# Four-tiles-per-word mask packing, a tensor-engine warm-up, and a reordered prologue and store path in the neighbour-decay kernel

A Trainium2 kernel in raw Bass, reviewed for correctness before it was run.

## The reference

~~~python
import numpy as np
import jax
import jax.numpy as jnp
def _softmax(x, axis=-1):
    return jax.nn.softmax(x, axis=axis)
def _gelu(x):
    return jax.nn.gelu(x, approximate=True)
def _silu(x):
    return jax.nn.silu(x)
def _sigmoid(x):
    return jax.nn.sigmoid(x)
def _layernorm(x, axis=-1, eps=1e-5):
    m = jnp.mean(x, axis=axis, keepdims=True)
    v = jnp.var(x, axis=axis, keepdims=True)
    return (x - m) / jnp.sqrt(v + eps)
def _scatter_add(tgt, idx, src, axis=0):
    return tgt.at[idx].add(src)
def _segment_sum(src, seg, n):
    return jax.ops.segment_sum(src, seg, n)
kernel_name = 'mk_adj_preln_d1_adj_64_8ca4f5'
def setup_inputs(seed: int = 0):
    np.random.seed(seed)
    _w = jnp.asarray
    def _rec_inputs():
        import jax
        import jax.numpy as jnp
        _gk = jax.random.key(seed)
        x = -9.806e-05 + 1 * jax.random.normal(jax.random.fold_in(_gk, 1), (4096, 64), jnp.float32)
        _a = jax.random.bernoulli(jax.random.fold_in(_gk, 2), 0.0078125, (4096, 4096))
        _af = _a.astype(jnp.float32)
        adj = _af
        return x, adj
    x, adj = _rec_inputs()
    def _L0_gnn_setup():
        import jax, jax.numpy as jnp
        import numpy as np
        N, D_IN, D_OUT = (8192, 64, 64)
        MAX_NEIGH = 100
        DECAY = 0.5
        key = jax.random.key(seed)
        k1, k2, k3, k4 = jax.random.split(key, 4)
        stdv = 1.0 / np.sqrt(D_OUT)
        inputs = {'input': jax.random.normal(k1, (N, D_IN), dtype=jnp.float32), 'adj': jax.random.randint(k2, (N, N), 0, 2).astype(jnp.float32), 'weight': jax.random.uniform(k3, (D_IN, D_OUT), minval=-stdv, maxval=stdv, dtype=jnp.float32), 'bias': jax.random.uniform(k4, (D_OUT,), minval=-stdv, maxval=stdv, dtype=jnp.float32)}
        return inputs
    _L0_gnn_all = _L0_gnn_setup()
    _L0_gnn_in = {k: v for k, v in _L0_gnn_all.items() if k in ('weight', 'bias', )}
    del _L0_gnn_all
    return {
        "x": x,
        "adj": adj,
        "L0_gnn_weight": _L0_gnn_in["weight"],
        "L0_gnn_bias": _L0_gnn_in["bias"],
    }
def reference(x, adj, L0_gnn_weight, L0_gnn_bias):
    import jax
    import jax.numpy as jnp
    def _L0_gnn_ref(input, adj, weight, bias):
        import jax, jax.numpy as jnp
        import numpy as np
        N, D_IN, D_OUT = (8192, 64, 64)
        MAX_NEIGH = 100
        DECAY = 0.5
        support = input @ weight
        mask = (adj != 0).astype(support.dtype)
        rank = jnp.cumsum(mask, axis=1)
        deg = rank[:, -1:]
        k = jnp.minimum(deg, float(MAX_NEIGH))
        pos = rank - (deg - k)
        w = mask * jnp.where(pos > 0, DECAY ** (k - pos), 0.0)
        out = w @ support + bias
        return out
    h = jnp.maximum(_layernorm(x, axis=-1), 0.0)
    x = x + _L0_gnn_ref(h, adj, L0_gnn_weight, L0_gnn_bias)
    return x
_drawn_inputs = setup_inputs
def setup_inputs(seed=0):
    import zlib
    import numpy as np
    out = dict(_drawn_inputs(seed))
    spreads = {}
    factors = {}
    for name, (base, spread) in spreads.items():
        noise = np.random.default_rng([zlib.crc32(name.encode()), seed]).standard_normal(out[name].shape)
        drawn = base * np.exp(spread * noise) if base else spread * noise
        out[name] = jnp.asarray(drawn.astype(out[name].dtype))
    for name, factor in factors.items():
        out[name] = (out[name] * factor).astype(out[name].dtype)
    return out
~~~

## The kernel before

This version passed the check below.

~~~python
from contextlib import ExitStack
import concourse.bass as bass
from concourse import mybir
ALU = mybir.AluOpType
ACT = mybir.ActivationFunctionType
AX = mybir.AxisListType
F32 = mybir.dt.float32
F16 = mybir.dt.float16
BF16 = mybir.dt.bfloat16
FP8 = mybir.dt.float8e4
I16 = mybir.dt.int16
I32 = mybir.dt.int32
U32 = mybir.dt.uint32
P = 128
MAX_NEIGH = 100
EXP_ONE = 128
BF16_BIAS = 127
BIAS = MAX_NEIGH * EXP_ONE
SET_BIT = 0x40
SET = 2.0
PAIR_BITS = 0x40404040
DROP = 16384
EPS = 1e-5
HALF_BITS = 11
SUP_BITS = 10
OUT_BITS = BF16_BIAS - MAX_NEIGH
LN_BOUND_FLOOR = 2.0 ** -100
def neighbour_decay_kernel(nc, x, adj, weight, bias, out):
    N, D = x.shape
    TILES = N // P
    CH = 2
    CT = 4
    ROWS = CT * P
    EB = 4
    COLS = EB * P
    UNITS = N // COLS
    GROUPS = N // (CH * ROWS)
    RING = 4
    QT = 8
    QUARTS = TILES // QT
    assert D == 64 and TILES == 32 and UNITS == 8 and UNITS % RING == 0
    adj_v = adj.rearrange("(g h t p) j -> g h p t j", h=CH, t=CT, p=P)
    x_v = x.rearrange("(s p t) d -> p s t d", p=P, t=CT)
    out_v = out.rearrange("(g h p t) d -> g h p t d", h=CH, t=CT, p=P)
    bias_v = bias.rearrange("(a d) -> a d", a=1)
    with ExitStack() as ctx:
        def sb(name, shape, dt):
            return ctx.enter_context(nc.sbuf_tensor(name, shape, dt))
        def psum(name):
            return ctx.enter_context(nc.psum_tensor(name, [P, 512], F32))
        def sem(name):
            return ctx.enter_context(nc.semaphore(name))
        adj_ring = sb("adj_ring", [P, RING, CH, CT, COLS], F32)
        mask = sb("mask", [P, 2, CH, CT, COLS], FP8)
        packed = sb("packed", [P, 2, CH, CT // 2, P], U32)
        mask_t = sb("mask_t", [P, 2, CH, ROWS, EB], FP8)
        wts = sb("wts", [P, CH, 2 * EB, ROWS], I16)
        acc_sb = sb("acc_sb", [P, CH, ROWS], F32)
        ident = sb("ident", [P, P], F32)
        ones = sb("ones", [P, P], F32)
        this_block = sb("this_block", [P, P], BF16)
        to_left = sb("to_left", [P, P], BF16)
        unscale = sb("unscale", [P, D], F32)
        xs = sb("xs", [P, TILES, D], F32)
        bias_sb = sb("bias_sb", [P, D], F32)
        out_sb = sb("out_sb", [P, TILES, D], F32)
        cen = sb("cen", [P, TILES, D], F32)
        sq = sb("sq", [P, TILES, D], F32)
        row_sum = sb("row_sum", [P, TILES], F32)
        mean = sb("mean", [P, TILES], F32)
        sq_sum = sb("sq_sum", [P, TILES], F32)
        var = sb("var", [P, TILES], F32)
        std = sb("std", [P, TILES], F32)
        rstd0 = sb("rstd0", [P, TILES], F32)
        nw1 = sb("nw1", [P, TILES], F32)
        nw2 = sb("nw2", [P, TILES], F32)
        nw3 = sb("nw3", [P, TILES], F32)
        rstd = sb("rstd", [P, TILES], F32)
        h_sb = sb("h_sb", [P, TILES, D], F32)
        h_t = sb("h_t", [D, TILES * P], F32)
        w_sb = sb("w_sb", [D, D], F32)
        w_abs = sb("w_abs", [D, D], F32)
        w_sc = sb("w_sc", [D, D], F32)
        bound = sb("bound", [P, D], F32)
        pow2 = sb("pow2", [P, D], F32)
        inv2 = sb("inv2", [D, D], F32)
        rest = sb("rest", [P, TILES, D], F32)
        support = sb("support", [P, TILES, 2, D], F16)
        words_ps = [psum(f"words_ps{i}") for i in range(2)]
        count_ps = [psum(f"count_ps{h}") for h in range(CH)]
        acc_ps = [psum(f"acc_ps{h}") for h in range(CH)]
        rows_ps = [psum(f"rows_ps{h}") for h in range(CH)]
        load_done = [[sem(f"load_done{r}_{h}") for h in range(CH)] for r in range(RING)]
        x_loaded = [sem(f"x_loaded{n}") for n in range(QUARTS)]
        w_loaded = sem("w_loaded")
        bias_loaded = sem("bias_loaded")
        pool_step = sem("pool_step")
        ident_set = sem("ident_set")
        count_mats_set = sem("count_mats_set")
        unscale_set = sem("unscale_set")
        ones_set = sem("ones_set")
        x_bias_set = sem("x_bias_set")
        mean_set = sem("mean_set")
        centred = sem("centred")
        squared = sem("squared")
        var_set = sem("var_set")
        std_set = sem("std_set")
        rstd0_set = sem("rstd0_set")
        h_set = sem("h_set")
        w_abs_set = sem("w_abs_set")
        bound_ready = sem("bound_ready")
        w_scaled = sem("w_scaled")
        unscale_ready = sem("unscale_ready")
        h_turned = sem("h_turned")
        h_t_set = sem("h_t_set")
        support_ready = sem("support_ready")
        high_set = sem("high_set")
        rest_set = sem("rest_set")
        support_set = sem("support_set")
        dve_step = sem("dve_step")
        mask_ready = [sem(f"mask_ready{h}") for h in range(CH)]
        packed_ready = sem("packed_ready")
        words_ready = sem("words_ready")
        mask_t_ready = sem("mask_t_ready")
        count_ready = [sem(f"count_ready{h}") for h in range(CH)]
        wts_ready = [sem(f"wts_ready{h}") for h in range(CH)]
        product_done = [sem(f"product_done{h}") for h in range(CH)]
        acc_copied = [sem(f"acc_copied{h}") for h in range(CH)]
        rows_ready = [sem(f"rows_ready{h}") for h in range(CH)]
        out_ready = [sem(f"out_ready{h}") for h in range(CH)]
        out_stored = [sem(f"out_stored{h}") for h in range(CH)]
        def wait_apart(eng, s, value):
            eng.wait_ge(s, value)
            if not isinstance(value, int):
                eng.sem_inc(waits_carried, 1)
        def quart(t, n):
            return t[:, QT * (QUARTS - 1 - n):QT * (QUARTS - n)]
        waits_carried = sem("waits_carried")
        block = ctx.enter_context(nc.Block())
        @block.sync
        def _(sp):
            def load(g, c, again):
                for h in range(CH):
                    if again:
                        wait_apart(sp, mask_ready[h], UNITS * g + c - RING + 1)
                    j0 = N - COLS * (c + 1)
                    sp.dma_start(adj_ring[:, c % RING, h], adj_v[g, h, :, :, j0:j0 + COLS])\
                      .then_inc(load_done[c % RING][h], 16)
            for c in range(UNITS):
                if c < QUARTS:
                    t0 = QT * (QUARTS - 1 - c)
                    sp.dma_start(xs[:, t0:t0 + QT].rearrange("p (s t) d -> p s t d", t=CT),
                                 x_v[:, t0 // CT:(t0 + QT) // CT]).then_inc(x_loaded[c], 16)
                load(0, c, c >= RING)
            with sp.Fori(1, GROUPS) as g:
                for c in range(UNITS):
                    load(g, c, True)
        @block.gpsimd
        def _(pool):
            steps = [0]
            def then_next(ins):
                steps[0] += 1
                ins.then_inc(pool_step, 1)
                pool.wait_ge(pool_step, steps[0])
            def fill_where(t, keep, base, step, cm, fill):
                return nc.gpsimd.affine_select(out=t, in_=t, compare_op=keep, fill=fill, base=base,
                                               pattern=[[step, t.shape[1]]], channel_multiplier=cm)
            then_next(nc.gpsimd.memset(ident[:], 0.0))
            fill_where(ident[:], ALU.not_equal, 0, -1, 1, 1.0).then_inc(ident_set, 1)
            then_next(nc.gpsimd.memset(this_block[:], 0.0))
            then_next(fill_where(this_block[:], ALU.is_ge, 0, 1, -1, -EXP_ONE / SET))
            then_next(fill_where(this_block[:], ALU.not_equal, 0, 1, -1, DROP / SET))
            then_next(nc.gpsimd.memset(to_left[:], -EXP_ONE / SET))
            then_next(fill_where(to_left[:], ALU.is_ge, 0, 1, -1, 0.0))
            fill_where(to_left[:], ALU.not_equal, 0, 1, -1, -(EXP_ONE + DROP) / SET).then_inc(count_mats_set, 1)
            nc.gpsimd.memset(ones[:], 1.0).then_inc(ones_set, 1)
            then_next(nc.gpsimd.memset(unscale[:], 0.0))
            then_next(fill_where(unscale[:], ALU.not_equal, 0, -1, 1, 2.0 ** (OUT_BITS - SUP_BITS)))
            fill_where(unscale[:], ALU.not_equal, -D, -1, 1,
                       2.0 ** (OUT_BITS - SUP_BITS - HALF_BITS)).then_inc(unscale_set, 1)
            def centre(n):
                pool.wait_ge(x_loaded[n], 16)
                pool.wait_ge(mean_set, n + 1)
                nc.gpsimd.tensor_tensor(quart(cen, n), quart(xs, n),
                                        quart(mean, n).unsqueeze(2).broadcast_to([P, QT, D]),
                                        ALU.subtract).then_inc(centred, 1)
            def normalise(n):
                pool.wait_ge(rstd0_set, n + 1)
                then_next(nc.gpsimd.tensor_tensor(quart(nw1, n), quart(rstd0, n), quart(rstd0, n), ALU.mult))
                pool.wait_ge(var_set, n + 1)
                then_next(nc.gpsimd.tensor_tensor(quart(nw2, n), quart(nw1, n), quart(var, n), ALU.mult))
                then_next(nc.gpsimd.tensor_scalar(quart(nw3, n), quart(nw2, n), -0.5, 1.5, ALU.mult, ALU.add))
                then_next(nc.gpsimd.tensor_tensor(quart(rstd, n), quart(rstd0, n), quart(nw3, n), ALU.mult))
                nc.gpsimd.tensor_tensor(quart(h_sb, n), quart(cen, n),
                                        quart(rstd, n).unsqueeze(2).broadcast_to([P, QT, D]),
                                        ALU.mult).then_inc(h_set, 1)
            for n in range(QUARTS):
                centre(n)
                normalise(n)
            pool.wait_ge(bias_loaded, 16)
            nc.gpsimd.tensor_tensor(out_sb[:], xs[:], bias_sb[:].unsqueeze(1).broadcast_to([P, TILES, D]),
                                    ALU.add).then_inc(x_bias_set, 1)
            for g in range(GROUPS):
                for h in range(CH):
                    pool.wait_ge(out_ready[h], g + 1)
                    t0 = CH * CT * g + CT * h
                    pool.dma_start(out_v[g, h], out_sb[:, t0:t0 + CT]).then_inc(out_stored[h], 16)
            for h in range(CH):
                pool.wait_ge(out_stored[h], 16 * GROUPS)
        @block.scalar
        def _(act):
            def weights(g, c, k):
                for h in range(CH):
                    act.wait_ge(count_ready[h], EB * (UNITS * g + c) + k + 1)
                    nc.scalar.activation(wts[:, h, EB * (c % 2) + k, :], count_ps[h][:], ACT.Relu,
                                         bias=float(BIAS - DROP)).then_inc(wts_ready[h], 1)
            def square(n):
                act.wait_ge(centred, n + 1)
                nc.scalar.activation(quart(sq, n), quart(cen, n), ACT.Square).then_inc(squared, 1)
            def root(n):
                act.wait_ge(var_set, n + 1)
                nc.scalar.activation(quart(std, n), quart(var, n), ACT.Sqrt).then_inc(std_set, 1)
            def copy_h_t(n):
                act.wait_ge(h_turned, n + 1)
                c0 = P * QT * (QUARTS - 1 - n)
                dst = h_t[:, c0:c0 + P * QT].rearrange("d (s p a b) -> d b s a p", s=QT // CT, p=P, a=2)
                for b in range(2):
                    src = rows_ps[0][b * D:(b + 1) * D, :].rearrange("d (s a p) -> d s a p", s=QT // CT, a=2)
                    nc.scalar.activation(dst[:, b], src, ACT.Relu).then_inc(h_t_set, 1)
            def high_half(n):
                act.wait_ge(support_ready, n + 1)
                nc.scalar.activation(quart(support, n)[:, :, 0, :], rows_ps[1][:].rearrange("p (t d) -> p t d", d=D),
                                     ACT.Copy).then_inc(high_set, 1)
            def low_half(n):
                act.wait_ge(rest_set, n + 1)
                nc.scalar.activation(quart(support, n)[:, :, 1, :], quart(rest, n), ACT.Copy,
                                     scale=float(2 ** HALF_BITS)).then_inc(support_set, 1)
            act.dma_start(w_sb[:], weight).then_inc(w_loaded, 16)
            act.dma_start(bias_sb[:], bias_v.broadcast_to([P, D])).then_inc(bias_loaded, 16)
            act.preload_act_table(ACT.Sqrt)
            act.wait_ge(w_loaded, 16)
            nc.scalar.activation(w_abs[:], w_sb[:], ACT.Abs).then_inc(w_abs_set, 1)
            square(0)
            root(0)
            copy_h_t(0)
            high_half(0)
            for c in range(UNITS + 1):
                new, turned, made = (c + 2) // 2, (c + 1) // 2, c // 2
                for k in range(EB):
                    weights(0, c, k)
                    if c % 2 and turned < QUARTS and k == 2:
                        copy_h_t(turned)
                    if c % 2 == 0 and new < QUARTS and k in (1, 2):
                        (square, root)[k - 1](new)
                    if c % 2 == 0 and 0 < made < QUARTS and k == 0:
                        high_half(made)
                    if c % 2 == 0 and made < QUARTS and k == (0 if c == 0 else 3):
                        low_half(made)
            with act.Fori(1, GROUPS - 1) as g:
                for c in range(1, UNITS + 1):
                    for k in range(EB):
                        weights(g, c, k)
            for c in range(1, UNITS):
                for k in range(EB):
                    weights(GROUPS - 1, c, k)
            act.wait_ge(rows_ready[1], GROUPS - 1)
            act.wait_ge(product_done[1], TILES * GROUPS)
            nc.scalar.activation(acc_sb[:, 1], acc_ps[1][:], ACT.Copy).then_inc(acc_copied[1], 1)
        @block.vector
        def _(dve):
            steps = [0]
            def then_next(ins):
                steps[0] += 1
                ins.then_inc(dve_step, 1)
                dve.wait_ge(dve_step, steps[0])
            def make_mask(g, c, h):
                wait_apart(dve, load_done[c % RING][h], 16 * ((UNITS // RING) * g + c // RING + 1))
                src = adj_ring[:, c % RING, h].rearrange("p t (e q) -> p t e q", e=EB)
                dst = mask[:, c % 2, h].rearrange("p t (q e) -> p t e q", e=EB)
                nc.vector.tensor_scalar(dst, src, 0.0, SET, ALU.not_equal, ALU.mult, saturate=False)\
                  .then_inc(mask_ready[h], 1)
            def pack(g, c):
                u = UNITS * g + c
                for h in range(CH):
                    dve.wait_ge(mask_ready[h], u + 1)
                if not (g is 0 and c < 2):
                    dve.wait_ge(words_ready, u - 1)
                tiles = mask[:, c % 2].rearrange("p h (a b) n -> p (h a) b n", b=2).bitcast(U32)
                nc.vector.scalar_tensor_tensor(out=packed[:, c % 2].rearrange("p h a q -> p (h a) q"),
                                               in0=tiles[:, :, 1], scalar=1, in1=tiles[:, :, 0],
                                               op0=ALU.logical_shift_right, op1=ALU.bitwise_or)\
                  .then_inc(packed_ready, 1)
            def unpack(g, c):
                dve.wait_ge(words_ready, UNITS * g + c + 1)
                words = words_ps[c % 2][:].bitcast(U32).rearrange("p (m i) -> p m i", i=P)
                tiles = mask_t[:, c % 2].rearrange("p h (a b i) e -> p (h a) b (i e)", a=CT // 2, b=2).bitcast(U32)
                for b in range(2):
                    nc.vector.tensor_scalar(tiles[:, :, b], words, b, PAIR_BITS, ALU.logical_shift_left,
                                            ALU.bitwise_and).then_inc(mask_t_ready, 1)
            def copy_sums(g, chains):
                for h in chains:
                    dve.wait_ge(product_done[h], TILES * (g + 1))
                    nc.vector.tensor_copy(acc_sb[:, h], acc_ps[h][:]).then_inc(acc_copied[h], 1)
            def add_rows(g):
                for h in range(CH):
                    dve.wait_ge(rows_ready[h], g + 1)
                    rows = rows_ps[h][:, 0:CT * D].rearrange("p (t d) -> p t d", t=CT)
                    place = out_sb[:, bass.ds(CH * CT * g + CT * h, CT), :]
                    nc.vector.tensor_tensor(place, rows, place, ALU.add).then_inc(out_ready[h], 1)
            def means(n):
                dve.wait_ge(x_loaded[n], 16)
                then_next(nc.vector.tensor_reduce(quart(row_sum, n), quart(xs, n), AX.X, ALU.add))
                nc.vector.tensor_scalar(quart(mean, n), quart(row_sum, n), 1.0 / D, None, ALU.mult)\
                  .then_inc(mean_set, 1)
            def variances(n):
                dve.wait_ge(squared, n + 1)
                then_next(nc.vector.tensor_reduce(quart(sq_sum, n), quart(sq, n), AX.X, ALU.add))
                nc.vector.tensor_scalar(quart(var, n), quart(sq_sum, n), 1.0 / D, EPS, ALU.mult, ALU.add)\
                  .then_inc(var_set, 1)
            def reciprocals(n):
                dve.wait_ge(std_set, n + 1)
                nc.vector.reciprocal(quart(rstd0, n), quart(std, n)).then_inc(rstd0_set, 1)
            def leave_rest(n):
                dve.wait_ge(high_set, n + 1)
                nc.vector.tensor_tensor(quart(rest, n), rows_ps[1][:].rearrange("p (t d) -> p t d", d=D),
                                        quart(support, n)[:, :, 0, :], ALU.subtract).then_inc(rest_set, 1)
            def scales():
                dve.wait_ge(w_loaded, 16)
                dve.wait_ge(bound_ready, 1)
                then_next(nc.vector.tensor_scalar(bound[:], rows_ps[1][:, 0:D], LN_BOUND_FLOOR, None, ALU.max))
                then_next(nc.vector.tensor_scalar(pow2[:].bitcast(I32), bound[:].bitcast(I32), 0x7F800000, None,
                                                  ALU.bitwise_and))
                then_next(nc.vector.reciprocal(inv2[:], pow2[0:D]))
                nc.vector.scalar_tensor_tensor(out=w_sc[:], in0=w_sb[:], scalar=float(2 ** SUP_BITS), in1=inv2[:],
                                               op0=ALU.mult, op1=ALU.mult).then_inc(w_scaled, 1)
                dve.wait_ge(unscale_set, 1)
                nc.vector.tensor_tensor(unscale[:], unscale[:], pow2[:], ALU.mult).then_inc(unscale_ready, 1)
            def stage(g, c, first=False):
                new, made = (c + 2) // 2, c // 2
                entering = first and c % 2 == 0 and new < QUARTS
                last = g is GROUPS - 1
                if entering:
                    means(new)
                if not (last and c + 2 >= UNITS):
                    make_mask(g, c + 2, 0)
                if entering:
                    variances(new)
                if not (last and c + 1 >= UNITS):
                    unpack(g, c + 1)
                if first and c % 2 == 0 and 0 < made < QUARTS:
                    leave_rest(made)
                if entering:
                    reciprocals(new)
                if c == UNITS:
                    copy_sums(g, range(CH))
                if not (last and c + 2 >= UNITS):
                    make_mask(g, c + 2, 1)
                    pack(g, c + 2)
                if c == 1 and not first:
                    add_rows(g - 1)
            means(0)
            make_mask(0, 0, 0)
            variances(0)
            reciprocals(0)
            scales()
            make_mask(0, 0, 1)
            pack(0, 0)
            unpack(0, 0)
            leave_rest(0)
            for h in range(CH):
                make_mask(0, 1, h)
            pack(0, 1)
            for c in range(UNITS):
                stage(0, c, True)
            dve.wait_ge(x_bias_set, 1)
            stage(0, UNITS, True)
            with dve.Fori(1, GROUPS - 1) as g:
                for c in range(1, UNITS + 1):
                    stage(g, c)
            for c in range(1, UNITS):
                stage(GROUPS - 1, c)
            copy_sums(GROUPS - 1, [0])
            add_rows(GROUPS - 1)
        @block.tensor
        def _(pe):
            def turn_words(g, c):
                pe.wait_ge(packed_ready, UNITS * g + c + 1)
                for m in range(CH * CT // 2):
                    ins = nc.tensor.transpose(words_ps[c % 2][:, m * P:(m + 1) * P],
                                              packed[:, c % 2].rearrange("p h a q -> p (h a) q")[:, m].bitcast(F32),
                                              ident[:])
                ins.then_inc(words_ready, 1)
            def masks_of(c, h, k):
                return mask_t[:, c % 2, h, :, EB - 1 - k]
            def count(g, c, k, h):
                u = UNITS * g + c
                first = c % UNITS == 0 and k == 0
                if not (g is 0 and c == 0 and first):
                    wait_apart(pe, wts_ready[h], EB * u + k)
                if not first:
                    pc, pk = (c, k - 1) if k else (c - 1, EB - 1)
                    nc.tensor.matmul(count_ps[h][:], to_left[:], masks_of(pc, h, pk), start=False, stop=True,
                                     skip_group_check=True)
                if k == 0 and h == 0:
                    wait_apart(pe, mask_t_ready, 2 * (u + 1))
                nc.tensor.matmul(count_ps[h][:], this_block[:], masks_of(c, h, k), start=first, stop=True,
                                 skip_group_check=True).then_inc(count_ready[h], 1)
            def product(g, c, k, h):
                if c == 0 and k == 0:
                    if g is not 0:
                        pe.wait_ge(acc_copied[h], g)
                pe.wait_ge(wts_ready[h], EB * (UNITS * g + c) + k + 1)
                if g is 0 and c % 2 == 0 and k == 0:
                    pe.wait_ge(support_set, c // 2 + 1)
                b = TILES - 1 - EB * c - k
                nc.tensor.matmul(acc_ps[h][:], support[:, b].rearrange("p s d -> p (s d)"),
                                 wts[:, h, EB * (c % 2) + k, :].bitcast(BF16),
                                 start=(c == 0 and k == 0), stop=(c == UNITS - 1 and k == EB - 1))\
                  .then_inc(product_done[h], 1)
            def turn_h(n):
                if n:
                    pe.wait_ge(h_t_set, 2 * n)
                pe.wait_ge(h_set, n + 1)
                for a in range(QT // 2):
                    t = QT * (QUARTS - 1 - n) + 2 * a
                    ins = nc.tensor.transpose(rows_ps[0][:, a * P:(a + 1) * P],
                                              h_sb[:, t:t + 2, :].rearrange("p t d -> p (t d)"), ident[:])
                ins.then_inc(h_turned, 1)
            def make_support(n):
                if n == 0:
                    pe.wait_ge(w_scaled, 1)
                else:
                    pe.wait_ge(rest_set, n)
                pe.wait_ge(h_t_set, 2 * (n + 1))
                for a in range(QT):
                    j = P * (QT * (QUARTS - 1 - n) + a)
                    ins = nc.tensor.matmul(rows_ps[1][:, a * D:(a + 1) * D], h_t[:, j:j + P], w_sc[:],
                                           start=True, stop=True, skip_group_check=True)
                ins.then_inc(support_ready, 1)
            def unit(g, c, first=False):
                closing = c == UNITS
                turned = (c + 1) // 2
                for k in range(EB):
                    for h in range(CH):
                        count(g, c, k, h)
                        for kk in ([[0, 1], [2], [3], []][k] if closing else [k]) if c else []:
                            product(g, c - 1, kk, h)
                    if k == 1 and not (g is GROUPS - 1 and c == UNITS - 1):
                        turn_words(g, c + 1)
                    if k == 1 and c == 1 and not first:
                        to_rows(g - 1)
                    if first and c % 2 and turned < QUARTS and k == 2:
                        turn_h(turned)
                    if first and c % 2 and turned < QUARTS and k == 3:
                        make_support(turned)
            def to_rows(g):
                for h in range(CH):
                    pe.wait_ge(acc_copied[h], g + 1)
                    for t in range(CT):
                        ins = nc.tensor.matmul(rows_ps[h][:, t * D:(t + 1) * D], acc_sb[:, h, t:ROWS:CT], unscale[:],
                                               start=True, stop=True, skip_group_check=True)
                    ins.then_inc(rows_ready[h], 1)
            pe.wait_ge(ident_set, 1)
            pe.wait_ge(ones_set, 1)
            pe.wait_ge(w_abs_set, 1)
            nc.tensor.matmul(rows_ps[1][:, 0:D], ones[0:D, :], w_abs[:], start=True, stop=True)\
              .then_inc(bound_ready, 1)
            turn_h(0)
            turn_words(0, 0)
            make_support(0)
            pe.wait_ge(count_mats_set, 1)
            for c in range(UNITS):
                unit(0, c, first=True)
            pe.wait_ge(unscale_ready, 1)
            unit(0, UNITS, first=True)
            with pe.Fori(1, GROUPS - 1) as g:
                for c in range(1, UNITS + 1):
                    unit(g, c)
            for c in range(1, UNITS):
                unit(GROUPS - 1, c)
            for h in range(CH):
                for k in range(EB):
                    product(GROUPS - 1, UNITS - 1, k, h)
            to_rows(GROUPS - 1)
def kernel(x, adj, L0_gnn_weight, L0_gnn_bias):
    import numpy as np
    import concourse.bacc as bacc
    from concourse.bass_utils import run_bass_kernel_spmd
    nc = bacc.Bacc("TRN2", target_bir_lowering=False, num_devices=1)
    ins = {"x": x, "adj": adj, "weight": L0_gnn_weight, "bias": L0_gnn_bias}
    arrays = {f"in_{n}": np.ascontiguousarray(a) for n, a in ins.items()}
    args = [nc.dram_tensor(n, a.shape, mybir.dt.from_np(a.dtype), kind="ExternalInput").ap()
            for n, a in arrays.items()]
    out = nc.dram_tensor("out", x.shape, F32, kind="ExternalOutput").ap()
    neighbour_decay_kernel(nc, *args, out)
    r = run_bass_kernel_spmd(nc, [arrays], core_ids=[0])
    return r.results[0]["out"]
~~~

## The change

The mask of four row tiles is now folded into one 32-bit word by two shift-or steps, so each unit needs two transposes where it needed four. Four shift-and-mask instructions unfold the words again. Sixteen throw-away matmuls warm the tensor engine, and the first support product moves behind the first counts. The low half of the support moves from the scalar engine to GpSimd, while the bias load and the last group's stores go to the sync queue.

~~~diff
--- before.py
+++ after.py
@@ -17,9 +17,9 @@
 BF16_BIAS = 127
 BIAS = MAX_NEIGH * EXP_ONE
 SET_BIT = 0x40
 SET = 2.0
-PAIR_BITS = 0x40404040
+BYTES_BIT = 0x40404040
 DROP = 16384
 EPS = 1e-5
 HALF_BITS = 11
 SUP_BITS = 10
@@ -37,8 +37,9 @@
     GROUPS = N // (CH * ROWS)
     RING = 4
     QT = 8
     QUARTS = TILES // QT
+    WARM_UP = 16
     assert D == 64 and TILES == 32 and UNITS == 8 and UNITS % RING == 0
     adj_v = adj.rearrange("(g h t p) j -> g h p t j", h=CH, t=CT, p=P)
     x_v = x.rearrange("(s p t) d -> p s t d", p=P, t=CT)
     out_v = out.rearrange("(g h p t) d -> g h p t d", h=CH, t=CT, p=P)
@@ -51,9 +52,10 @@
         def sem(name):
             return ctx.enter_context(nc.semaphore(name))
         adj_ring = sb("adj_ring", [P, RING, CH, CT, COLS], F32)
         mask = sb("mask", [P, 2, CH, CT, COLS], FP8)
-        packed = sb("packed", [P, 2, CH, CT // 2, P], U32)
+        pairs = sb("pairs", [P, CH, CT // 2, P], U32)
+        packed = sb("packed", [P, 2, CH, P], U32)
         mask_t = sb("mask_t", [P, 2, CH, ROWS, EB], FP8)
         wts = sb("wts", [P, CH, 2 * EB, ROWS], I16)
         acc_sb = sb("acc_sb", [P, CH, ROWS], F32)
         ident = sb("ident", [P, P], F32)
@@ -118,8 +120,9 @@
         rest_set = sem("rest_set")
         support_set = sem("support_set")
         dve_step = sem("dve_step")
         mask_ready = [sem(f"mask_ready{h}") for h in range(CH)]
+        pairs_ready = sem("pairs_ready")
         packed_ready = sem("packed_ready")
         words_ready = sem("words_ready")
         mask_t_ready = sem("mask_t_ready")
         count_ready = [sem(f"count_ready{h}") for h in range(CH)]
@@ -127,8 +130,9 @@
         product_done = [sem(f"product_done{h}") for h in range(CH)]
         acc_copied = [sem(f"acc_copied{h}") for h in range(CH)]
         rows_ready = [sem(f"rows_ready{h}") for h in range(CH)]
         out_ready = [sem(f"out_ready{h}") for h in range(CH)]
+        last_stored = [sem(f"last_stored{h}") for h in range(CH)]
         out_stored = [sem(f"out_stored{h}") for h in range(CH)]
         def wait_apart(eng, s, value):
             eng.wait_ge(s, value)
             if not isinstance(value, int):
@@ -145,17 +149,28 @@
                         wait_apart(sp, mask_ready[h], UNITS * g + c - RING + 1)
                     j0 = N - COLS * (c + 1)
                     sp.dma_start(adj_ring[:, c % RING, h], adj_v[g, h, :, :, j0:j0 + COLS])\
                       .then_inc(load_done[c % RING][h], 16)
+            def load_x(n):
+                t0 = QT * (QUARTS - 1 - n)
+                sp.dma_start(xs[:, t0:t0 + QT].rearrange("p (s t) d -> p s t d", t=CT),
+                             x_v[:, t0 // CT:(t0 + QT) // CT]).then_inc(x_loaded[n], 16)
             for c in range(UNITS):
-                if c < QUARTS:
-                    t0 = QT * (QUARTS - 1 - c)
-                    sp.dma_start(xs[:, t0:t0 + QT].rearrange("p (s t) d -> p s t d", t=CT),
-                                 x_v[:, t0 // CT:(t0 + QT) // CT]).then_inc(x_loaded[c], 16)
+                if c == 0:
+                    load_x(0)
                 load(0, c, c >= RING)
+                if 1 <= c < QUARTS:
+                    load_x(c)
+            sp.dma_start(bias_sb[:], bias_v.broadcast_to([P, D])).then_inc(bias_loaded, 16)
             with sp.Fori(1, GROUPS) as g:
                 for c in range(UNITS):
                     load(g, c, True)
+            for h in range(CH):
+                sp.wait_ge(out_ready[h], GROUPS)
+                t0 = CH * CT * (GROUPS - 1) + CT * h
+                sp.dma_start(out_v[GROUPS - 1, h], out_sb[:, t0:t0 + CT]).then_inc(last_stored[h], 16)
+            for h in range(CH):
+                sp.wait_ge(last_stored[h], 16)
         @block.gpsimd
         def _(pool):
             steps = [0]
             def then_next(ins):
@@ -193,21 +208,32 @@
                 then_next(nc.gpsimd.tensor_tensor(quart(rstd, n), quart(rstd0, n), quart(nw3, n), ALU.mult))
                 nc.gpsimd.tensor_tensor(quart(h_sb, n), quart(cen, n),
                                         quart(rstd, n).unsqueeze(2).broadcast_to([P, QT, D]),
                                         ALU.mult).then_inc(h_set, 1)
-            for n in range(QUARTS):
+            def low_half(n):
+                pool.wait_ge(rest_set, n + 1)
+                nc.gpsimd.tensor_scalar(quart(support, n)[:, :, 1, :], quart(rest, n), float(2 ** HALF_BITS), None,
+                                        ALU.mult).then_inc(support_set, 1)
+            centre(0)
+            normalise(0)
+            low_half(0)
+            centre(1)
+            normalise(1)
+            for n in range(2, QUARTS):
                 centre(n)
+                low_half(n - 1)
                 normalise(n)
+            low_half(QUARTS - 1)
             pool.wait_ge(bias_loaded, 16)
             nc.gpsimd.tensor_tensor(out_sb[:], xs[:], bias_sb[:].unsqueeze(1).broadcast_to([P, TILES, D]),
                                     ALU.add).then_inc(x_bias_set, 1)
-            for g in range(GROUPS):
+            for g in range(GROUPS - 1):
                 for h in range(CH):
                     pool.wait_ge(out_ready[h], g + 1)
                     t0 = CH * CT * g + CT * h
                     pool.dma_start(out_v[g, h], out_sb[:, t0:t0 + CT]).then_inc(out_stored[h], 16)
             for h in range(CH):
-                pool.wait_ge(out_stored[h], 16 * GROUPS)
+                pool.wait_ge(out_stored[h], 16 * (GROUPS - 1))
         @block.scalar
         def _(act):
             def weights(g, c, k):
                 for h in range(CH):
@@ -230,33 +256,25 @@
             def high_half(n):
                 act.wait_ge(support_ready, n + 1)
                 nc.scalar.activation(quart(support, n)[:, :, 0, :], rows_ps[1][:].rearrange("p (t d) -> p t d", d=D),
                                      ACT.Copy).then_inc(high_set, 1)
-            def low_half(n):
-                act.wait_ge(rest_set, n + 1)
-                nc.scalar.activation(quart(support, n)[:, :, 1, :], quart(rest, n), ACT.Copy,
-                                     scale=float(2 ** HALF_BITS)).then_inc(support_set, 1)
             act.dma_start(w_sb[:], weight).then_inc(w_loaded, 16)
-            act.dma_start(bias_sb[:], bias_v.broadcast_to([P, D])).then_inc(bias_loaded, 16)
             act.preload_act_table(ACT.Sqrt)
             act.wait_ge(w_loaded, 16)
             nc.scalar.activation(w_abs[:], w_sb[:], ACT.Abs).then_inc(w_abs_set, 1)
             square(0)
             root(0)
             copy_h_t(0)
-            high_half(0)
             for c in range(UNITS + 1):
                 new, turned, made = (c + 2) // 2, (c + 1) // 2, c // 2
                 for k in range(EB):
                     weights(0, c, k)
                     if c % 2 and turned < QUARTS and k == 2:
                         copy_h_t(turned)
                     if c % 2 == 0 and new < QUARTS and k in (1, 2):
                         (square, root)[k - 1](new)
-                    if c % 2 == 0 and 0 < made < QUARTS and k == 0:
+                    if c % 2 == 0 and made < QUARTS and k == 0:
                         high_half(made)
-                    if c % 2 == 0 and made < QUARTS and k == (0 if c == 0 else 3):
-                        low_half(made)
             with act.Fori(1, GROUPS - 1) as g:
                 for c in range(1, UNITS + 1):
                     for k in range(EB):
                         weights(g, c, k)
@@ -285,19 +303,24 @@
                     dve.wait_ge(mask_ready[h], u + 1)
                 if not (g is 0 and c < 2):
                     dve.wait_ge(words_ready, u - 1)
                 tiles = mask[:, c % 2].rearrange("p h (a b) n -> p (h a) b n", b=2).bitcast(U32)
-                nc.vector.scalar_tensor_tensor(out=packed[:, c % 2].rearrange("p h a q -> p (h a) q"),
+                nc.vector.scalar_tensor_tensor(out=pairs[:].rearrange("p h a q -> p (h a) q"),
                                                in0=tiles[:, :, 1], scalar=1, in1=tiles[:, :, 0],
                                                op0=ALU.logical_shift_right, op1=ALU.bitwise_or)\
-                  .then_inc(packed_ready, 1)
+                  .then_inc(pairs_ready, 1)
+                dve.wait_ge(pairs_ready, u + 1)
+                nc.vector.scalar_tensor_tensor(out=packed[:, c % 2], in0=pairs[:, :, 1], scalar=2,
+                                               in1=pairs[:, :, 0], op0=ALU.logical_shift_right,
+                                               op1=ALU.bitwise_or).then_inc(packed_ready, 1)
             def unpack(g, c):
                 dve.wait_ge(words_ready, UNITS * g + c + 1)
-                words = words_ps[c % 2][:].bitcast(U32).rearrange("p (m i) -> p m i", i=P)
-                tiles = mask_t[:, c % 2].rearrange("p h (a b i) e -> p (h a) b (i e)", a=CT // 2, b=2).bitcast(U32)
-                for b in range(2):
-                    nc.vector.tensor_scalar(tiles[:, :, b], words, b, PAIR_BITS, ALU.logical_shift_left,
-                                            ALU.bitwise_and).then_inc(mask_t_ready, 1)
+                words = words_ps[c % 2][:, 0:CH * P].bitcast(U32).rearrange("p (h i) -> p h i", i=P)
+                tiles = mask_t[:, c % 2].rearrange("p h (t i) e -> p h t (i e)", t=CT).bitcast(U32)
+                for t in range(CT):
+                    ins = nc.vector.tensor_scalar(tiles[:, :, t], words, t, BYTES_BIT, ALU.logical_shift_left,
+                                                  ALU.bitwise_and)
+                ins.then_inc(mask_t_ready, 1)
             def copy_sums(g, chains):
                 for h in chains:
                     dve.wait_ge(product_done[h], TILES * (g + 1))
                     nc.vector.tensor_copy(acc_sb[:, h], acc_ps[h][:]).then_inc(acc_copied[h], 1)
@@ -361,15 +384,15 @@
             means(0)
             make_mask(0, 0, 0)
             variances(0)
             reciprocals(0)
-            scales()
             make_mask(0, 0, 1)
             pack(0, 0)
+            scales()
             unpack(0, 0)
+            make_mask(0, 1, 0)
             leave_rest(0)
-            for h in range(CH):
-                make_mask(0, 1, h)
+            make_mask(0, 1, 1)
             pack(0, 1)
             for c in range(UNITS):
                 stage(0, c, True)
             dve.wait_ge(x_bias_set, 1)
@@ -384,12 +407,11 @@
         @block.tensor
         def _(pe):
             def turn_words(g, c):
                 pe.wait_ge(packed_ready, UNITS * g + c + 1)
-                for m in range(CH * CT // 2):
-                    ins = nc.tensor.transpose(words_ps[c % 2][:, m * P:(m + 1) * P],
-                                              packed[:, c % 2].rearrange("p h a q -> p (h a) q")[:, m].bitcast(F32),
-                                              ident[:])
+                for h in range(CH):
+                    ins = nc.tensor.transpose(words_ps[c % 2][:, h * P:(h + 1) * P],
+                                              packed[:, c % 2, h].bitcast(F32), ident[:])
                 ins.then_inc(words_ready, 1)
             def masks_of(c, h, k):
                 return mask_t[:, c % 2, h, :, EB - 1 - k]
             def count(g, c, k, h):
@@ -401,9 +423,9 @@
                     pc, pk = (c, k - 1) if k else (c - 1, EB - 1)
                     nc.tensor.matmul(count_ps[h][:], to_left[:], masks_of(pc, h, pk), start=False, stop=True,
                                      skip_group_check=True)
                 if k == 0 and h == 0:
-                    wait_apart(pe, mask_t_ready, 2 * (u + 1))
+                    wait_apart(pe, mask_t_ready, u + 1)
                 nc.tensor.matmul(count_ps[h][:], this_block[:], masks_of(c, h, k), start=first, stop=True,
                                  skip_group_check=True).then_inc(count_ready[h], 1)
             def product(g, c, k, h):
                 if c == 0 and k == 0:
@@ -450,9 +472,9 @@
                     if k == 1 and c == 1 and not first:
                         to_rows(g - 1)
                     if first and c % 2 and turned < QUARTS and k == 2:
                         turn_h(turned)
-                    if first and c % 2 and turned < QUARTS and k == 3:
+                    if first and (c % 2 and turned < QUARTS and k == 3 or c == 0 and k == 0):
                         make_support(turned)
             def to_rows(g):
                 for h in range(CH):
                     pe.wait_ge(acc_copied[h], g + 1)
@@ -464,12 +486,14 @@
             pe.wait_ge(ones_set, 1)
             pe.wait_ge(w_abs_set, 1)
             nc.tensor.matmul(rows_ps[1][:, 0:D], ones[0:D, :], w_abs[:], start=True, stop=True)\
               .then_inc(bound_ready, 1)
+            pe.wait_ge(count_mats_set, 1)
+            for _ in range(WARM_UP):
+                nc.tensor.matmul(count_ps[0][:], to_left[:], to_left[:].unsqueeze(1).broadcast_to([P, 4, P]),
+                                 start=True, stop=True, skip_group_check=True)
+            turn_words(0, 0)
             turn_h(0)
-            turn_words(0, 0)
-            make_support(0)
-            pe.wait_ge(count_mats_set, 1)
             for c in range(UNITS):
                 unit(0, c, first=True)
             pe.wait_ge(unscale_ready, 1)
             unit(0, UNITS, first=True)
~~~

## The check

The check is the build for the chip, then a run in the instruction-level simulator with its race detector on. The run must end, and the outputs must be finite and agree with the reference within bounds. The ways it can end:

A. it passes
B. a data race: two accesses to the same memory (SBUF, PSUM or DRAM) that nothing orders, a PSUM bank conflict among them
C. a semaphore race: a wait that different increments can meet, or an increment or clear that is not ordered with a wait and can change what the wait sees
D. deadlock or hang: instructions wait on each other for ever, whether the build finds the cycle, the simulator stops, or the run times out
E. NaN or inf turns up in an output or on the way
F. wrong values: finite, but they differ from the reference by more than the check allows
G. a read of memory that was never written or still holds another tile's data, or an access out of bounds
H. the build refuses the kernel: no space, an operand or instruction that the hardware rules do not allow, or a check of the builder such as low-precision accumulation
I. the chip stops the program with an error

## The review, before the run

**Bit layout.** A set byte is 0x40. The first step gives `pairs[h,a]` = tile 2a | tile 2a+1 >> 1, and the second ORs in `pairs[:, :, 1]` >> 2. Tile t therefore sits at 0x40 >> t, down to 0x08, and never leaves its byte. `unpack` shifts left by t and keeps 0x40404040; bits spilling into the next byte land on 0x01 and 0x02 and are masked off. The largest word is 0x78787878 with exponent field 0xF0, so no word is inf or NaN as F32. Subnormal words already passed through the transpose in the old version.

**Shapes.** `words` is [P, 2, 128] and `tiles[:, :, t]` is [P, 2, 128], with row t*128+i as in `adj_v`. Only columns 0:256 of `words_ps` are read, and the two transposes write exactly those. `pairs` plus the smaller `packed` take 4096 bytes per partition, as before. All eight PSUM banks were already in use and none is added.

**`pairs` (single buffer).** The read after write is held by `dve.wait_ge(pairs_ready, u + 1)`. The next overwrite comes in a later `pack`. An `unpack` always stands between, and its `words_ready` wait follows the transposes of the previous `packed`. This holds for pack(0,0), unpack(0,0), pack(0,1) and in every stage.

**`packed` and `mask`.** `words_ready >= u - 1` still protects `packed[c % 2]`. The mask overwrite at stage c follows unpack(c), hence pack(c).

**`mask_t_ready`.** There is now one increment per unit, on the last of four DVE writes, against a wait of `u + 1`; 32 unpacks meet 32 units. This relies on in-order completion on VectorE. The old code already relied on that: `to_rows(g)` overwrites `rows_ps` on the strength of `acc_copied`, which is issued after `add_rows(g - 1)`. PE's reuse of `words_ps` in `turn_words(g, c + 1)` follows `mask_t_ready` for unit c, so unpack(c-1) has finished.

**Prologue deadlock.**
- PE runs bound, warm-up, `turn_words(0,0)`, `turn_h(0)`, count(0,0,0), then `make_support(0)`.
- DVE runs `pack(0,0)`, `scales`, `unpack(0,0)`, `make_mask(0,1,0)`, `leave_rest(0)`.
- ACT runs `copy_h_t(0)`, `weights(0,0,0)`, `high_half(0)`.
- `leave_rest(0)` needs `high_set`, which needs `support_ready`. That needs `w_scaled` and two `h_t_set`, both reachable by then. `weights(0,0,0)` needs `mask_t_ready` 1, already given.
- Pool's `low_half(0)` precedes `centre(1)`, which needs `means(1)`, itself after `leave_rest(0)`; no cycle.
- For n = 2 and 3, `centre(n)` precedes `low_half(n - 1)`, as DVE needs, because `variances(n)` comes before `leave_rest(n - 1)` in a stage.

**`make_support` condition.** `and` binds before `or`, so the calls are (c=0,k=0) and (c=1,3,5,k=3), for n = 0 to 3. `rows_ps[1]` is guarded by `w_scaled` for n = 0 and by `rest_set >= n` afterwards.

**Support halves.** Pool writes slot 1 after `rest_set`, which follows `high_set`. One `support_set` therefore covers both halves for `product`. The scale is a power of two and the output is still F16.

**Warm-up.** It reads `to_left` after `count_mats_set`. It writes `count_ps[0]` with `start=True`; nobody reads that, and the first count matmul also has `start=True`. The moving operand is [P, 4, 128] and the output [P, 512]: 512 columns, one bank, equal element counts. A builder demanding identical shapes would refuse it.

**Stores.** Pool stores groups 0 to 2 and waits for 48. SP waits `out_ready[h] >= 4` and uses its own `last_stored`, 16 each. The bias DMA waits behind load(0,7), which needs only four masks; `x_bias_set` is needed much later.

**Least trust.** The warm-up operand's shape comes first, then the single increment over four VectorE writes. The arithmetic and ordering found no fault in either.

A 0.81, B 0.05, C 0.02, D 0.03, E 0.01, F 0.03, G 0.01, H 0.04, I 0.00

Forecast: A

## The result

The version passed the check.

## An earlier try

An earlier version of this change failed with a data race:

~~~text
RaceCondition: Single-core race (core 0)
READ(pairs) without proper synchronization with prior op WRITE(pairs) which is DVE instruction #190, but this READ is only synchronized with DVE instructions through #189.
Prior Instruction I-1127 : DVE TensorScalarPtr wait:S[words_ready]>=R[DVE_tmp_1124] out=[dt.uint32@pairs_set:[[512, 128], [1, 512]]] in=[dt.uint32@mask_set+1152:[[2048, 128], [256, 4], [1, 128]], 1, dt.uint32@mask_set+1024:[[2048, 128], [256, 4], [1, 128]]] op0=AluOpType.logical_shift_right reverse0=False op1=AluOpType.bitwise_or reverse1=False apply_transpose=False is_tensor_scalar_addr=False is_scalar_tensor_tensor=True is_tensor_tensor_scan=False negate_second_output=False  update:S[dve_step]++1
[cut]
~~~

From that version to this one:

~~~diff
--- before.py
+++ after.py
@@ -121,6 +121,7 @@
         support_set = sem("support_set")
         dve_step = sem("dve_step")
         mask_ready = [sem(f"mask_ready{h}") for h in range(CH)]
+        pairs_ready = sem("pairs_ready")
         packed_ready = sem("packed_ready")
         words_ready = sem("words_ready")
         mask_t_ready = sem("mask_t_ready")
@@ -303,9 +304,11 @@
                 if not (g is 0 and c < 2):
                     dve.wait_ge(words_ready, u - 1)
                 tiles = mask[:, c % 2].rearrange("p h (a b) n -> p (h a) b n", b=2).bitcast(U32)
-                then_next(nc.vector.scalar_tensor_tensor(out=pairs[:].rearrange("p h a q -> p (h a) q"),
-                                                         in0=tiles[:, :, 1], scalar=1, in1=tiles[:, :, 0],
-                                                         op0=ALU.logical_shift_right, op1=ALU.bitwise_or))
+                nc.vector.scalar_tensor_tensor(out=pairs[:].rearrange("p h a q -> p (h a) q"),
+                                               in0=tiles[:, :, 1], scalar=1, in1=tiles[:, :, 0],
+                                               op0=ALU.logical_shift_right, op1=ALU.bitwise_or)\
+                  .then_inc(pairs_ready, 1)
+                dve.wait_ge(pairs_ready, u + 1)
                 nc.vector.scalar_tensor_tensor(out=packed[:, c % 2], in0=pairs[:, :, 1], scalar=2,
                                                in1=pairs[:, :, 0], op0=ALU.logical_shift_right,
                                                op1=ALU.bitwise_or).then_inc(packed_ready, 1)
~~~

## Which parts matter

Each of these was run through the same check:

- the change without its part at lines 158 to 203 (from `@block.gpsimd`) of the kernel before: deadlocked ("DeadlockException: Deadlock detected! / simulate(): machine quiescent with 30 timeline(s) still parked — deadlock: /   core 0 I-1454: parked on DeviceAcquire { device: Engine { engine: PE, component: WAIT_STAGE }, role: OTHER, parts: DeviceParts { mask: 65535, mode: 0 } }")
- the change without its part at lines 209 to 246 (from `pool.wait_ge(out_stored[h], 16 * GROUPS)`) of the kernel before: failed with a data race ("RaceCondition: Single-core race (core 0) / WRITE(support) without proper synchronization with prior op WRITE(support) which is Activation instruction #8, but this WRITE is only synchronized with Activation instructions through #7. / Prior Instruction I-351 : ACT Activation wait:S[support_ready]>=1 out=[dt.float16@support_set+3072:[[4096, 128], [128, 8], [1, 64]]] in=[dt.float32@rows_ps1_set:[[512, 128], [1, 512]], 0, 1, 0] func=ActivationFunctionType.Copy  update:S[high_set]++1")

## Why

**The `pairs` hand-over (decided by the earlier try).** `pack` writes `pairs` and the next VectorE instruction reads it. Program order on VectorE does not satisfy the race detector. The earlier try wrapped the first instruction in `then_next`, and the tool reported "READ(pairs) without proper synchronization with prior op WRITE(pairs)".

`then_next` waits for a Python counter, and the body of `dve.Fori(1, GROUPS - 1)` is built once. Counting the steps before the loop gives four from `means`, four from `variances`, three from `scales` and eleven from `pack`, 22 in all. The first `pack` in the loop body would therefore wait for 23. That is exact on trip g = 1. Eight packs run per trip, so on g = 2 the same instruction raises `dve_step` to 31 while the wait still asks for 23. It is met before the write.

The reported writer waits on a register (`S[words_ready]>=R[DVE_tmp_1124]`), which places it in the loop. It reads the odd half of `mask`, which fits `pack(2, 3)`, though the message does not print the trip.

The passing version uses `dve.wait_ge(pairs_ready, u + 1)` with `u = UNITS * g + c`, so the value moves with the trip. The packs run u = 0 to 10 before the loop, 11 to 18 and 19 to 26 in it, and 27 to 31 after it. Each increments once, so every wait is exact.

**Reuse of `pairs`.** The wait `words_ready >= u - 1` in `pack` is too weak to protect the previous pack's read. The `unpack` before it in each stage protects it, since it waits for `words_ready >= u`. That comes from transposes that ran after the previous `packed_ready`. Putting `pack` before `unpack` would lose this wait and leave the `mask_ready[h] >= u + 1` waits in `pack`, which are met by VectorE instructions issued after the previous pack's read (not run).

**One increment for four unpacks.** Only the last instruction increments `mask_t_ready`, and the wait is now `u + 1`. The detector's wording, "synchronized with DVE instructions through #189", describes a prefix of an engine's instructions, and the pass agrees with that. Keeping the old `2 * (u + 1)` would leave PE waiting for 2 when one unpack has given 1 (not run).

**Moving `low_half` to GpSimd.** Without the part from line 158, the run deadlocked. That variant has no Pool `low_half`, while ACT's copy is also gone. No instruction increments `support_set`, so PE cannot get past `product(0, 0, 0, 0)`, reached in `unit(0, 1)`. The message names a PE instruction but no semaphore.

The order on Pool matters too. `centre(n)` stands before `low_half(n - 1)` for n = 2 and 3. In stage(0, 2), `variances(2)` precedes `leave_rest(1)` and needs `centre(2)` by way of `square(2)`. With the two Pool calls exchanged, Pool would wait for `rest_set` while `rest_set` waits for Pool (not run).

**Moving `high_half(0)`.** Without the part from line 209, the old call before the loop stays while the loop also calls `high_half(0)`. Both write the same quarter at offset 3072 with no wait between them that orders the two writes, and the detector reported that pair. In the passing version only the loop calls it, after `weights(0, 0, 0)`, and PE runs the first counts and then `make_support(0)`.

**Stores.** Pool issues three stores per chain and waits for 48. SP stores group 3 on its own semaphores, one per chain. The mixed variant above also kept `16 * GROUPS` against three stores, which could not be met; the race came first.

**Not settled.** The two left-out parts show that the pieces must move together, not that each line is needed. No run isolates the warm-up, the bit packing or the bias load on SP.

## On a chip

The pass does not show whether the sixteen warm-up matmuls buy any speed: the Trainium skill's "TensorE: Matmul & The Clock Gate" says the clock rises after about 3.4 µs of activity in a free-running window, so any gain may vary from run to run. Nothing shown tests on a chip whether packed words that are subnormal as F32 pass through the transpose bit for bit.

## The review in hindsight

The forecast was right. The deciding step was "The read after write is held by `dve.wait_ge(pairs_ready, u + 1)`", together with the remark that an `unpack` always stands between two packs. Those two orderings cover the single `pairs` buffer, and the earlier try shows that the first of them is the place where this change had failed. The Pool ordering argument, that `centre(n)` must precede `low_half(n - 1)` because `variances(n)` comes before `leave_rest(n - 1)`, also stands up to the code.

Two real weaknesses remain. The review counted `mask_t_ready` over all 32 units but never counted `pairs_ready`, although that wait runs inside `Fori` and its value has to follow `g`. The `then_next` helper a few lines above it, with a Python counter, would have shown why a loop-dependent value matters there.

It also ranked the warm-up operand's shape and the single `mask_t_ready` increment as least trustworthy. The runs shown point instead at the `pairs` wait, at the hand-over of `low_half` between engines and at the moved call `high_half(0)`.

## What to carry to other kernels

When a step that writes and then reads a scratch buffer on the same engine is placed inside a device loop, check that the wait between them asks for a value computed from the loop variable. Here a helper that counts in Python was exact on the first trip and already satisfied on the second. When work moves from one engine or one place to another, list every increment and every call on both sides: a missing producer left a wait unmet here, and a call left behind wrote the same bytes twice. For a single buffer, find the wait that protects its reuse, since it may belong to a different step than the one that writes it.
